# A change to a kernel

A Trainium2 kernel in raw Bass. Each change is traced through the code before it is run; then its result is given, and at the end why.

## The inputs

From the reference program:

~~~python
kernel_name = 'mk_rec_standalone_d1_rec_r8_6dc839'
~~~

The reference program's inputs, by name, type and shape:

~~~text
r_Xi: int32 [2048, 32]
L0_rec_Xv: float32 [2048, 32, 1]
L0_rec_tables: float32 [32, 6250, 64]
L0_rec_Wqkv: float32 [3, 192, 64]
L0_rec_bqkv: float32 [3, 192]
L0_rec_Wo: float32 [3, 64, 64]
L0_rec_bo: float32 [3, 64]
L0_rec_Wr: float32 [64, 64]
L0_rec_br: float32 [64]
L0_rec_gamma: float32 [64]
L0_rec_beta: float32 [64]
L0_rec_Wf: float32 [2048, 1]
L0_rec_bf: float32 [1]
L0_rec_W1: float32 [2048, 1024]
L0_rec_b1: float32 [1024]
L0_rec_W2: float32 [1024, 512]
L0_rec_b2: float32 [512]
L0_rec_Wd: float32 [512, 1]
L0_rec_bd: float32 [1]
~~~

## The kernel

This version passes the check below. Parts that the changes do not touch are left out, as marked.

~~~python
from contextlib import ExitStack
import concourse.bass as bass
from concourse import mybir
F32 = mybir.dt.float32
BF16 = mybir.dt.bfloat16
I32 = mybir.dt.int32
ALU = mybir.AluOpType
ACT = mybir.ActivationFunctionType
AX = mybir.AxisListType
B, F, V, E, H, L = 2048, 32, 6250, 64, 4, 3
HD = E // H
D1, D2 = 1024, 512
P = 128
NJ = B // P
NDG = NJ // 2
PAIRS = 16
TOK = PAIRS * F
NT = B // (2 * PAIRS)
PB = P // PAIRS
PQ = PAIRS // 4
# ... lines 21 to 27 stand in the diff
EPS = 1e-5
SCALE = 1.0 / float(HD) ** 0.5
VC = E + H
def build(nc, Xi, Xv, tables, WqkvT, bqkv, WoT, bo, WrT, br, gamma, beta, Wf, bf,
          W1, b1, W2, b2, Wd, bd, ident_in, out):
    xT_dram = nc.dram_tensor("xT_scratch", (NT, P, TOK), F32, kind="Internal").ap()
    v_dram = nc.dram_tensor("v_scratch", (2, P, TOK), F32, kind="Internal").ap()
    with ExitStack() as ctx:
        def sb(name, shape, dt=F32, to=ctx):
            return to.enter_context(nc.sbuf_tensor(name, shape, dt))
        def sem(name):
            return ctx.enter_context(nc.semaphore(name))
        bank = [ctx.enter_context(nc.psum_tensor(f"bank{i}", [P, 512], F32)) for i in range(8)]
        ident = sb("ident", [P, P])
        dnn = sb("dnn", [P, NJ])
        wd_b = sb("wd_b", [P, D2])
        misc_loaded = sem("misc_loaded")
        phase_one(nc, ctx, sb, sem, bank, ident, dnn, wd_b, misc_loaded, xT_dram,
                  Xi, Xv, tables, W1, b1, W2, b2, Wd, ident_in)
        phase_two(nc, ctx, sb, sem, bank, ident, dnn, xT_dram, v_dram,
                  WqkvT, bqkv, WoT, bo, WrT, br, gamma, beta, Wf, bf, bd, out)
def phase_one(nc, ctx, sb, sem, bank, ident, dnn, wd_b, misc_loaded, xT_dram,
              Xi, Xv, tables, W1, b1, W2, b2, Wd, ident_in):
    with ExitStack() as ph:
# ... lines 52 to 58 left out
        xi = s1("xi", [P, NJ * F], I32)
        base = s1("base", [P, NJ * F], I32)
        neg = s1("neg", [P, NJ * F], I32)
        xv = s1("xv", [P, NJ * F])
        idx = [s1(f"idx{u}", [P, 2 * F], I32) for u in range(2)]
        emb = [s1(f"emb{u}", [P, 2, F, E]) for u in range(2)]
        pairs = s1("pairs", [P, F, 2, E])
        xt = s1("xt", [P, P, F])
        et = [s1(f"et{g}", [P, KC, P]) for g in range(2)]
        turn = s1("turn", [1, 1])
# ... lines 69 to 72 left out
        logit = s1("logit", [P, 1])
# ... lines 74 to 99 left out
        def _(sp):
            sp.dma_start(xi[:], Xi.rearrange("(p j) f -> p (j f)", j=NJ)).then_inc(setup_loaded, 16)
            sp.dma_start(xv[:], Xv.rearrange("(p j) f o -> p (j f o)", j=NJ)).then_inc(setup_loaded, 16)
            sp.dma_start(ident[:], ident_in).then_inc(setup_loaded, 16)
            sp.dma_start(b1r[:], b1.rearrange("(o n) -> o n", o=1)).then_inc(w_loaded, 16)
            sp.dma_start(b2r[:], b2.rearrange("(o n) -> o n", o=1)).then_inc(w_loaded, 16)
            sp.dma_start(wd_b[:], Wd.rearrange("n o -> (n o)").partition_broadcast(P)).then_inc(w_loaded, 16)
            sp.dma_start(w1[:], W1.rearrange("(c p) n -> p c n", p=P)).then_inc(w_loaded, 16)
            sp.dma_start(w2[:], W2.rearrange("(c p) n -> p c n", p=P)).then_inc(w_loaded, 16)
            with sp.Fori(0, NDG // 2) as k:
                for u in range(2):
                    sp.wait_ge(xt_banks, 2 + 8 * (2 * k + u + 1))
                    sp.dma_start(xT_dram[bass.ds((2 * k + u) * PB, PB)].rearrange("t p c -> p t c"),
                                 xt[:, :, :].rearrange("p (t a) f -> p t (a f)", t=PB)
                                 ).then_inc(xt_stored, 16)
            sp.wait_ge(xt_stored, 16 * NDG)
        @block.gpsimd
        def _(pool):
            pool.iota(base[:], [[0, NJ], [V, F]], base=0, channel_multiplier=0).then_inc(base_ready, 1)
            pool.memset(turn[:], 0.0).then_inc(base_ready, 1)
# ... lines 120 to 122 left out
            for u in range(2):
                gather(nc, pool, u, u, idx, xi, idx_cur, emb, rows, gathered, turn, gather_turn)
            with pool.Fori(1, NDG // 2) as k:
                for u in range(2):
                    pool.wait_ge(gathered[u], 32 * F * k)
                    pool.wait_ge(emb_read, 2 * k + u - 1)
                    gather(nc, pool, 2 * k + u, u, idx, xi, idx_cur, emb, rows, gathered, turn, gather_turn)
        @block.vector
        def _(dve):
# ... lines 132 to 134 left out
            dve.tensor_scalar(neg[:], xi[:], 0.0, float(V), ALU.is_lt, ALU.mult).then_inc(idx_all, 1)
            dve.wait_ge(idx_all, 1)
            dve.tensor_tensor(neg[:], xi[:], neg[:], ALU.add).then_inc(idx_all, 1)
# ... lines 138 to 140 left out
            dve.tensor_tensor(xi[:], neg[:], base[:], ALU.add).then_inc(idx_all, 1)
            dve.wait_ge(w_loaded, 80)
            with dve.Fori(0, NDG // 2) as k:
                for u in range(2):
                    d = 2 * k + u
                    dve.wait_ge(gathered[u], 32 * F * (k + 1))
                    xvd = xv[:, bass.ds(d * 2 * F, 2 * F)].rearrange("p (n o) -> p n o", o=1)\
                        .to_broadcast([P, 2 * F, E])
                    dve.wait_ge(xt_turned, 8 * d)
                    dve.tensor_tensor(pairs[:].rearrange("p f g e -> p g f e"), emb[u][:],
                                      xvd.rearrange("p (g f) e -> p g f e", g=2), ALU.mult).then_inc(pairs_ready, 1)
                    dve.wait_ge(pairs_ready, d + 1)
                    flat = emb[u][:, :, :, :].rearrange("p g f e -> p (g f) e")
                    dve.tensor_tensor(flat, flat, xvd, ALU.mult).then_inc(emb_scaled, 1)
                    for g in range(2):
                        j = 2 * d + g
                        for c in range(4):
                            dve.wait_ge(et_turned, 4 * j + c + 1)
                            dve.tensor_copy(et[g][:, 4 * c:4 * c + 4, :],
                                            bank[2 + c % 2][:, :].rearrange("p (a b) -> p a b", a=4)
                                            ).then_inc(et_copied, 1)
                    for g in range(2):
                        j = 2 * d + g
                        for c in range(2):
                            dve.wait_ge(h1t_turned, 2 * j + c + 1)
                            dve.tensor_copy(h1t[:, 4 * c:4 * c + 4, :],
                                            bank[2 + c][:, :].rearrange("p (a b) -> p a b", a=4)
                                            ).then_inc(h1t_copied, 1)
                        dve.wait_ge(h2_relu, j + 1)
                        dve.tensor_tensor_reduce(h2w[:], h2[:], wd_b[:], 1.0, 0.0, ALU.mult, ALU.add,
                                                 logit[:]).then_inc(dnn_done, 1)
                        dve.wait_ge(dnn_done, j + 1)
                        dve.tensor_copy(dnn[:, bass.ds(j, 1)], logit[:]).then_inc(dnn_stored, 1)
                        dve.wait_ge(dnn_stored, j + 1)
        @block.scalar
        def _(act):
            act.wait_ge(ones_ready, 1)
            act.activation(h2[0:1, 0:P], ones1[:], ACT.Copy).then_inc(xt_banks, 2)
            with act.Fori(0, NDG // 2) as k:
                for u in range(2):
                    d = 2 * k + u
                    act.wait_ge(xt_stored, 16 * d)
                    for c in range(8):
                        act.wait_ge(xt_turned, 8 * d + c + 1)
                        act.activation(xt[:, :, 4 * c:4 * c + 4].rearrange("p a f -> p f a"),
                                       bank[c % 2][:, :].rearrange("p (f a) -> p f a", f=4),
                                       ACT.Copy).then_inc(xt_banks, 1)
                    for g in range(2):
                        j = 2 * d + g
                        for n in range(2):
# ... lines 191 to 193 left out
                            act.activation(h1[:, 512 * n:512 * n + 512], bank[4 + n][:, :],
                                           ACT.Relu).then_inc(h1_relu, 1)
                        act.wait_ge(h2_done, j + 1)
                        act.wait_ge(dnn_done, j)
                        act.activation(h2[:], bank[6][:, :], ACT.Relu).then_inc(h2_relu, 1)
        @block.tensor
        def _(pe):
# ... lines 201 to 203 left out
            with pe.Fori(0, NDG // 2) as k:
                for u in range(2):
                    d = 2 * k + u
                    pe.wait_ge(pairs_ready, d + 1)
                    for c in range(8):
                        pe.wait_ge(xt_banks, 8 * d + c + 1)
                        for i in range(4):
                            last = pe.transpose(bank[c % 2][:, P * i:P * i + P],
                                                pairs[:, 4 * c + i, :, :], ident[:])
                        last.then_inc(xt_turned, 1)
                    for g in range(2):
                        j = 2 * d + g
                        pe.wait_ge(emb_scaled, d + 1)
                        for c in range(4):
                            if c >= 2:
                                pe.wait_ge(et_copied, 4 * j + c - 1)
                            elif g == 1:
# ... lines 221 to 223 left out
                            for i in range(4):
                                m = 4 * c + i
                                last = pe.transpose(bank[2 + c % 2][:, P * i:P * i + P],
                                                    emb[u][:, g, 2 * m:2 * m + 2, :], ident[:])
                            last.then_inc(et_turned, 1)
                        if g == 1:
                            pe.transpose(bank[7][:, 0:P], ident[:], ident[:]).then_inc(emb_read, 1)
                    for g in range(2):
# ... lines 232 to 237 left out
                        for n in range(2):
                            cols = slice(512 * n, 512 * n + 512)
                            pe.matmul(bank[4 + n][:, :], ones1[:], b1r[:, cols], start=True, stop=False)
                            for c in range(KC):
                                last = pe.matmul(bank[4 + n][:, :], et[g][:, c, :], w1[:, c, cols],
                                                 start=False, stop=(c == KC - 1))
                            last.then_inc(h1_done, 1)
# ... lines 245 to 247 left out
                        for c in range(2):
                            for i in range(4):
                                m = 4 * c + i
                                last = pe.transpose(bank[2 + c][:, P * i:P * i + P],
                                                    h1[:, P * m:P * m + P], ident[:])
                            last.then_inc(h1t_turned, 1)
                        pe.wait_ge(h2_relu, j)
                        pe.matmul(bank[6][:, :], ones1[:], b2r[:], start=True, stop=False)
                        pe.wait_ge(h1t_copied, 2 * j + 2)
                        for c in range(KC2):
                            last = pe.matmul(bank[6][:, :], h1t[:, c, :], w2[:, c, :],
                                             start=False, stop=(c == KC2 - 1))
                        last.then_inc(h2_done, 1)
def gather(nc, pool, d, u, idx, xi, idx_cur, emb, rows, gathered, turn, gather_turn):
    pool.tensor_copy(idx[u][:], xi[:, bass.ds(d * 2 * F, 2 * F)]).then_inc(idx_cur, 1)
    pool.wait_ge(idx_cur, d + 1)
    pool.tensor_tensor(turn[:], turn[:], turn[:], ALU.mult).then_inc(gather_turn, 1)
    for g in range(2):
        for f in range(F):
            pool.indirect_dma_start(emb[u][:, g, f, :], None, rows,
                                    bass.IndirectOffsetOnAxis(idx[u][:, g * F + f:g * F + f + 1], 0)
                                    ).then_inc(gathered[u], 16)
def phase_two(nc, ctx, sb, sem, bank, ident, dnn, xT_dram, v_dram,
              WqkvT, bqkv, WoT, bo, WrT, br, gamma, beta, Wf, bf, bd, out):
    w = sb("w", [P, L, 5 * P])
# ... lines 273 to 281 stand in the diff
    wf = sb("wf", [P, F])
    bfd = sb("bfd", [P, 2])
    bias_f = sb("bias_f", [3, L, 2, 512])
    bias_t = sb("bias_t", [3, L, 2, 512])
    part = [sb(f"bias_part{i}", [3, L, 2, 512], BF16) for i in range(3)]
    bias3 = sb("bias3", [3, L, 2, 512], BF16)
    ones3 = sb("ones3", [3, P], BF16)
# ... lines 289 to 300 stand in the diff
    smax = sb("smax", [P, 2, PAIRS])
    s = sb("s", [P, 2, PAIRS, F])
    pr = sb("pr", [P, 2, PAIRS * F])
    pt = [sb(f"pt{i}", [P, 2, PAIRS * F]) for i in range(2)]
    rden = sb("rden", [P, 2 * PQ, H])
    on = sb("on", [P, 2 * PQ, E])
    ot = sb("ot", [P, TOK])
    y = sb("y", [P, 2 * PQ, E])
    ysum = sb("ysum", [P, 2 * PQ])
    cen = sb("cen", [P, 2 * PQ, E])
    sq = sb("sq", [P, 2 * PQ, E])
    sqs = sb("sqs", [P, 2 * PQ])
    var = sb("var", [P, 2 * PQ])
    rstd = sb("rstd", [P, 2 * PQ])
    xn = sb("xn", [P, 2 * PQ, E])
# ... lines 316 to 323 stand in the diff
    x_loaded = [sem(f"x_loaded{i}") for i in range(INFLIGHT)]
    v_stored = [sem(f"v_stored{i}") for i in range(2)]
    v_loaded = [sem(f"v_loaded{i}") for i in range(2)]
    def after(b, k, per=1):
        return (b + 1) * per + BODY * per * k
    def after2(b, k, per):
        return (b // 2 + 1) * per + BODY // 2 * per * k
    def over_slots(eng, stages):
        for m in range(LEAD):
            stages(m, 0)
# ... lines 334 to 340 stand in the diff
    block = ctx.enter_context(nc.Block())
    @block.sync
    def _(sp):
        sp.wait_ge(S["consts_zeroed"], 1)
        for l in range(L):
            for g in range(2):
                rows = slice(E * g, E * g + E)
                for col, part_w in ((QC, WqkvT[l, :, 0:E]), (KCOL, WqkvT[l, :, E:2 * E]),
                                    (VR, WqkvT[l, :, 2 * E:3 * E]), (VR + P, WrT), (OC, WoT[l])):
                    sp.dma_start(w[rows, l, col + E * g:col + E * g + E], part_w).then_inc(S["consts_loaded"], 16)
                with nc.allow_non_contiguous_dma(reason="64 bias values"):
                    sp.dma_start(bq[rows, l:l + 1], bqkv[l, 0:E].rearrange("(e o) -> e o", o=1)).then_inc(S["consts_loaded"], 16)
                    sp.dma_start(bk[rows, l:l + 1], bqkv[l, E:2 * E].rearrange("(e o) -> e o", o=1)).then_inc(S["consts_loaded"], 16)
            for a in range(2):
                for g in range(2):
                    for o, src in ((0, bqkv[l, 2 * E:3 * E]), (P, br)):
                        c0 = 256 * a + o + E * g
                        sp.dma_start(bias_f[:, l, 0, c0:c0 + E], src.partition_broadcast(3)).then_inc(S["consts_loaded"], 16)
            for a in range(8):
                sp.dma_start(bias_f[:, l, 1, E * a:E * a + E], bo[l].partition_broadcast(3)).then_inc(S["consts_loaded"], 16)
        with nc.allow_non_contiguous_dma(reason="small constants"):
            for g in range(2):
                rows = slice(E * g, E * g + E)
                sp.dma_start(gam[rows, :], gamma.rearrange("(e o) -> e o", o=1)).then_inc(S["consts_loaded"], 16)
                sp.dma_start(bet[rows, :], beta.rearrange("(e o) -> e o", o=1)).then_inc(S["consts_loaded"], 16)
                sp.dma_start(wf[rows, :], Wf.rearrange("(f e) o -> e (f o)", e=E)).then_inc(S["consts_loaded"], 16)
            sp.dma_start(bfd[:, 0:1], bf.partition_broadcast(P)).then_inc(S["consts_loaded"], 16)
            sp.dma_start(bfd[:, 1:2], bd.partition_broadcast(P)).then_inc(S["consts_loaded"], 16)
        def load_x(b, k):
            i = b % INFLIGHT
            turn = b // BODY
            if k is not 0 or b >= INFLIGHT:
                sp.wait_ge(S["vr_done"], after(b - INFLIGHT, k))
            sp.dma_start(x[i][:], xT_dram[bass.ds((turn + k) * INFLIGHT + i, 1)].rearrange("t p c -> (t p) c")
                         if k is not 0 else xT_dram[turn * INFLIGHT + i]).then_inc(x_loaded[i], 16)
        def stages(m, k):
# ... lines 377 to 389 stand in the diff
                                 src[h]).then_inc(v_loaded[i], 16)
        for b in range(2):
            load_x(b, 0)
        over_slots(sp, stages)
        sp.wait_ge(S["res_step"], 3)
        sp.dma_start(out.rearrange("(p j) o -> p (j o)", j=NJ), res[:]).then_inc(S["out_stored"], 16)
        sp.wait_ge(S["out_stored"], 16)
    n_consts = 16 * (L * (2 * 7 + 8 + 8) + 6 + 2)
    @block.gpsimd
    def _(pool):
        pool.memset(w[:], 0.0).then_inc(S["consts_zeroed"], 1)
        pool.memset(mhalf[:], -0.5).then_inc(S["ones_set"], 1)
        pool.memset(turn[:], 0.0).then_inc(S["ones_set"], 1)
        pool.wait_ge(S["ones_set"], 2)
        pool.wait_ge(S["consts_ready"], 1)
# ... lines 405 to 417 stand in the diff
        over_slots(pool, stages)
    @block.scalar
# ... lines 420 to 485 stand in the diff
        for i in range(2):
            dve.memset(vbd[i][:, :, :, :], 0.0).then_inc(S["vbd_zeroed"], 1)
        dve.wait_ge(S["vbd_zeroed"], 2)
        for i in range(2):
            for h in range(H):
                last = dve.memset(vbd[i][F * h:F * h + F, :, E + h:E + h + 1, :], 1.0)
        last.then_inc(S["vbd_ready"], 1)
        dve.tensor_reduce(gmask[:], ident[:].rearrange("p (g c) -> p g c", g=2), AX.X, ALU.add).then_inc(S["bias_step"], 1)
# ... lines 494 to 503 stand in the diff
        dve.wait_ge(S["bias_step"], 8)
        dve.tensor_copy(part[1][:], bias_t[:]).then_inc(S["bias_step"], 1)
        dve.wait_ge(S["bias_step"], 9)
        dve.tensor_tensor(part[2][:], bias_t[:], part[1][:], ALU.subtract).then_inc(S["bias_step"], 1)
        dve.tensor_scalar(bias3[:], part[0][:], ident[0:3, 0:1], None, ALU.mult).then_inc(S["bias_step"], 1)
        for i in range(1, 3):
            dve.wait_ge(S["bias_step"], 10 + i)
            dve.scalar_tensor_tensor(bias3[:].rearrange("p l a c -> p (l a c)"),
                                     part[i][:].rearrange("p l a c -> p (l a c)"), ident[0:3, i:i + 1],
# ... lines 513 to 579 stand in the diff
                if n >= 1:
                    dve.wait_ge(S["ot_done"], after(n - 1, k))
                for a in range(2):
                    last = dve.reciprocal(rden[:, PQ * a:PQ * a + PQ, :],
                                          bank[6 + a][:, 0:4 * VC].rearrange("p (a c) -> p a c", a=4)[:, :, E:VC])
                last.then_inc(S["rden_ready"], 1)
                dve.wait_ge(S["rden_ready"], after(n, k))
                for a in range(2):
                    last = dve.tensor_tensor(
                        on[:, PQ * a:PQ * a + PQ, :].rearrange("p a (h d) -> p a h d", h=H),
                        bank[6 + a][:, 0:4 * VC].rearrange("p (a c) -> p a c", a=4)[:, :, 0:E]
                        .rearrange("p a (h d) -> p a h d", h=H),
# ... lines 592 to 615 stand in the diff
            dve.wait_ge(S["res_step"], i + 1)
            dve.tensor_scalar(res[:], res[:], bfd[:, i:i + 1], None, ALU.add).then_inc(S["res_step"], 1)
    @block.tensor
    def _(pe):
        pe.wait_ge(S["consts_ready"], 1)
# ... lines 621 to 682 stand in the diff
                        for g in range(2):
                            c = VC * (2 * (a % 2) + g)
                            i = 2 * pair + g
                            last = pe.matmul(bank[6 + a // 2][F * p4:F * p4 + F, c:c + VC],
                                             pt[n % 2][:, i // 16, F * (i % 16):F * (i % 16) + F],
                                             vbd[n % 2][:, p4, :, PQ * g + a], start=True, stop=True)
# ... lines 689 to 704 stand in the diff
def kernel(**inputs):
    import numpy as np
    import concourse.bacc as bacc
    from concourse.bass_utils import run_bass_kernel_spmd as run
    def n(name):
        return np.asarray(inputs["L0_rec_" + name])
    arrays = {
        "Xi": np.ascontiguousarray(inputs["r_Xi"]),
        "Xv": n("Xv"), "tables": n("tables"),
        "WqkvT": np.ascontiguousarray(n("Wqkv").transpose(0, 2, 1)),
        "bqkv": n("bqkv"),
        "WoT": np.ascontiguousarray(n("Wo").transpose(0, 2, 1)),
        "bo": n("bo"),
        "WrT": np.ascontiguousarray(n("Wr").T),
        "br": n("br"), "gamma": n("gamma"), "beta": n("beta"),
        "Wf": n("Wf"), "bf": n("bf"), "W1": n("W1"), "b1": n("b1"),
        "W2": n("W2"), "b2": n("b2"), "Wd": n("Wd"), "bd": n("bd"),
        "ident": np.eye(P, dtype=np.float32),
# ... lines 723 to 730 left out
~~~

## The check

Each version is built for the chip and then run in the instruction-level simulator with its race detector on. The run must end, and the outputs must be finite and agree with the reference within bounds. A version can fail by a data race, a semaphore race, a deadlock, NaN or inf, wrong values, a read of memory that it has not written, or a refusal by the build. The simulator fills memory that was never written with NaN and refuses most reads of bytes that still belong to an earlier tile.

## Change 1, to the kernel above

~~~diff
--- before.py
+++ after.py
@@ -21,7 +21,7 @@
 SLOTS = NT * L
 INFLIGHT = 4
 BODY = INFLIGHT * L
-LEAD = 4
+LEAD = 5
 TURNS = (SLOTS - LEAD) // BODY
 KC = F * E // P
 KC2 = D1 // P
@@ -273,9 +273,9 @@
     QC, KCOL, VR, OC = 0, P, 2 * P, 4 * P
     bq = sb("bq", [P, L])
     bk = sb("bk", [P, L])
-    bqs = sb("bqs", [P, L])
-    bkm = sb("bkm", [P, L, 2])
+    bqm = sb("bqm", [P, L, 2])
     gmask = sb("gmask", [P, 2])
+    qmask = sb("qmask", [P, 2])
     hmask = sb("hmask", [P, H])
     gam = sb("gam", [P, 1])
     bet = sb("bet", [P, 1])
@@ -289,12 +289,12 @@
     mhalf = sb("mhalf", [P, 2 * PQ])
     turn = sb("turn2", [1, 1])
     x = [sb(f"x{i}", [P, TOK]) for i in range(INFLIGHT)]
-    xf = sb("xf", [P, PAIRS, F])
+    xf = [sb(f"xf{i}", [P, PAIRS, F]) for i in range(2)]
     xw = sb("xw", [P, PAIRS, F])
     z = sb("z", [P, NT * PAIRS])
-    q = sb("q", [P, TOK])
-    qbd = [sb(f"qbd{i}", [P, PAIRS, H, F]) for i in range(2)]
-    kbd = [sb(f"kbd{i}", [P, 2, TOK]) for i in range(2)]
+    kt = sb("kt", [P, TOK])
+    qg = [sb(f"qg{i}", [P, PAIRS, 2, F]) for i in range(2)]
+    kh = [sb(f"kh{i}", [P, PAIRS, H, F]) for i in range(2)]
     v = [sb(f"v{i}", [P, E, 2, PQ]) for i in range(2)]
     vbd = [sb(f"vbd{i}", [P, 4, VC, 2 * PQ]) for i in range(2)]
     r = [sb(f"r{i}", [P, PQ, P]) for i in range(4)]
@@ -316,8 +316,8 @@
     res = sb("res", [P, NJ])
     names = """consts_zeroed consts_loaded wf_loaded ones_set bias_step consts_ready vbd_zeroed vbd_ready
         k_done q_done vr_done s_done0 s_done1 pv_done ot_done o_done xt_done
-        k_ready q_ready qbd_turn qbd_ready r_ready v_ready ot_ready x_ready
-        max_step s_sub0 s_sub1 exp_done0 exp_done1 pt_ready0 pt_ready1
+        k_ready q_ready kh_turn kh_ready r_ready v_ready ot_ready x_ready
+        max_step s_sub0 s_sub1 exp_done0 exp_done1 pt_turned0 pt_turned1 pt_ready0 pt_ready1
         rden_ready on_ready y_sum_ready y_ready ysum_ready cen_ready sq_ready sqs_ready var_ready
         rstd_ready xn_ready xw_ready z_ready att_done res_step out_stored""".split()
     S = {n: sem(n) for n in names}
@@ -334,7 +334,7 @@
         with eng.Fori(0, TURNS) as k:
             for m in range(LEAD, LEAD + BODY):
                 stages(m, k)
-        for m in range(LEAD + BODY * TURNS, SLOTS + 3):
+        for m in range(LEAD + BODY * TURNS, SLOTS + 4):
             stages(m, 0)
     def live(n):
         return 0 <= n < SLOTS
@@ -377,13 +377,14 @@
             n = m + 2
             if live(n) and (n % BODY) < INFLIGHT:
                 load_x(n, k)
-            if live(m):
-                i = m % 2
-                if m < 2:
+            if live(m - 1):
+                n = m - 1
+                i = n % 2
+                if n < 2:
                     sp.wait_ge(S["vbd_ready"], 1)
-                sp.wait_ge(S["v_ready"], after(m, k))
+                sp.wait_ge(S["v_ready"], after(n, k))
                 sp.dma_start(v_dram[i], v[i][:, :, :, :].rearrange("p e g a -> p (e g a)")).then_inc(v_stored[i], 16)
-                sp.wait_ge(v_stored[i], after2(m, k, 16))
+                sp.wait_ge(v_stored[i], after2(n, k, 16))
                 src = v_dram[i].rearrange("(a t) (h c) -> h t a c", a=4, h=H)
                 for h in range(H):
                     sp.dma_start(vbd[i][F * h:F * h + F, :, HD * h:HD * h + HD, :].rearrange("t a d c -> t a (d c)"),
@@ -405,13 +406,14 @@
         def stages(m, k):
             if live(m):
                 i = m % 2
-                pool.wait_ge(S["q_ready"], after(m, k))
+                pool.wait_ge(S["k_ready"], after(m, k))
                 if m >= 2:
                     pool.wait_ge(S["s_done1"], after(m - 2, k))
-                pool.tensor_tensor(turn[:], turn[:], turn[:], ALU.mult).then_inc(S["qbd_turn"], 1)
+                pool.tensor_tensor(turn[:], turn[:], turn[:], ALU.mult).then_inc(S["kh_turn"], 1)
                 for h in range(H):
-                    last = pool.tensor_scalar(qbd[i][:, :, h, :], q[:].rearrange("p (a f) -> p a f", f=F), hmask[:, h:h + 1], 1.0, ALU.mult, ALU.mult)
-                last.then_inc(S["qbd_ready"], 1)
+                    last = pool.tensor_scalar(kh[i][:, :, h, :], kt[:].rearrange("p (a f) -> p a f", f=F),
+                                              hmask[:, h:h + 1], 1.0, ALU.mult, ALU.mult)
+                last.then_inc(S["kh_ready"], 1)
             if live(m - 3):
                 pool.wait_ge(S["var_ready"], after(m - 3, k))
                 pool.tensor_tensor(rstd[:], var[:], mhalf[:], ALU.pow).then_inc(S["rstd_ready"], 1)
@@ -420,66 +422,73 @@
     def _(act):
         act.wait_ge(S["consts_ready"], 1)
         def stages(m, k):
+            if live(m - 1):
+                n = m - 1
+                act.wait_ge(S["vr_done"], after(n, k))
+                if n >= 2:
+                    act.wait_ge(v_stored[n % 2], after2(n - 2, k, 16))
+                    act.wait_ge(S["pv_done"], after(n - 2, k))
+                for a in range(2):
+                    last = act.activation(v[n % 2][:, :, :, 2 * a:2 * a + 2].rearrange("p e g a -> p a g e"),
+                                          bank[2 + a][:, :].rearrange("p (a c) -> p a c", a=2)[:, :, 0:P]
+                                          .rearrange("p a (g e) -> p a g e", g=2), ACT.Copy)
+                last.then_inc(S["v_ready"], 1)
+                if n >= 4:
+                    act.wait_ge(S["y_sum_ready"], after(n - 4, k))
+                for a in range(2):
+                    last = act.activation(r[n % 4][:, 2 * a:2 * a + 2, :],
+                                          bank[2 + a][:, :].rearrange("p (a c) -> p a c", a=2)[:, :, P:2 * P], ACT.Relu)
+                last.then_inc(S["r_ready"], 1)
+            if live(m - 4):
+                n = m - 4
+                act.wait_ge(S["xt_done"], after(n, k))
+                if n % BODY // INFLIGHT == L - 1:
+                    act.wait_ge(S["xw_ready"], 1 + INFLIGHT * (n // BODY + k) + n % INFLIGHT)
+                    dst = xf[n % 2][:, :, :].rearrange("p a f -> p (a f)")
+                else:
+                    dst = x[n % INFLIGHT][:]
+                act.activation(dst, bank[1][:, :], ACT.Identity, bias=bet[:, 0:1], scale=gam[:, 0:1]).then_inc(S["x_ready"], 1)
+            if live(m - 1):
+                exp(m - 1, k, 0)
             if live(m - 3):
                 act.wait_ge(S["ot_done"], after(m - 3, k))
                 if m >= 4:
                     act.wait_ge(S["o_done"], after(m - 4, k))
                 act.activation(ot[:], bank[0][:, :], ACT.Copy).then_inc(S["ot_ready"], 1)
+            if live(m - 1):
+                exp(m - 1, k, 1)
             if live(m):
                 l = m % BODY // INFLIGHT
                 act.wait_ge(S["k_done"], after(m, k))
+                if m >= 1:
+                    act.wait_ge(S["kh_ready"], after(m - 1, k))
+                act.activation(kt[:], bank[1][:, :], ACT.Identity, bias=bk[:, l:l + 1]).then_inc(S["k_ready"], 1)
+                act.wait_ge(S["q_done"], after(m, k))
                 if m >= 2:
                     act.wait_ge(S["s_done1"], after(m - 2, k))
                 for g in range(2):
-                    last = act.activation(kbd[m % 2][:, g, :], bank[1][:, :], ACT.Identity,
-                                          bias=bkm[:, l, g:g + 1], scale=gmask[:, g:g + 1])
-                last.then_inc(S["k_ready"], 1)
-            if live(m - 1):
-                act.wait_ge(S["s_sub0"], after(m - 1, k))
-                if m >= 2:
-                    act.wait_ge(S["pt_ready0"], after(m - 2, k))
-                act.activation(pr[:, 0, :], s[:, 0, :, :].rearrange("p a b -> p (a b)"), ACT.Exp).then_inc(S["exp_done0"], 1)
-            if live(m):
-                act.wait_ge(S["q_done"], after(m, k))
-                if m >= 1:
-                    act.wait_ge(S["qbd_ready"], after(m - 1, k))
-                act.activation(q[:], bank[0][:, :], ACT.Identity, bias=bqs[:, l:l + 1], scale=SCALE).then_inc(S["q_ready"], 1)
-            if live(m - 1):
-                act.wait_ge(S["s_sub1"], after(m - 1, k))
-                if m >= 2:
-                    act.wait_ge(S["pt_ready1"], after(m - 2, k))
-                act.activation(pr[:, 1, :], s[:, 1, :, :].rearrange("p a b -> p (a b)"), ACT.Exp).then_inc(S["exp_done1"], 1)
+                    last = act.activation(qg[m % 2][:, :, g, :], bank[0][:, :].rearrange("p (a f) -> p a f", f=F),
+                                          ACT.Identity, bias=bqm[:, l, g:g + 1], scale=qmask[:, g:g + 1])
+                last.then_inc(S["q_ready"], 1)
+            if live(m - 1):
+                turned(m - 1, k, 0)
             if live(m - 3):
                 act.wait_ge(S["cen_ready"], after(m - 3, k))
                 if m >= 4:
                     act.wait_ge(S["sqs_ready"], after(m - 4, k))
                 act.activation(sq[:, :, :], cen[:, :, :], ACT.Square).then_inc(S["sq_ready"], 1)
-            if live(m):
-                act.wait_ge(S["vr_done"], after(m, k))
-                if m >= 4:
-                    act.wait_ge(S["y_sum_ready"], after(m - 4, k))
-                for n in range(2):
-                    last = act.activation(r[m % 4][:, 2 * n:2 * n + 2, :],
-                                          bank[2 + n][:, :].rearrange("p (a c) -> p a c", a=2)[:, :, P:2 * P], ACT.Relu)
-                last.then_inc(S["r_ready"], 1)
-            if live(m - 3):
-                n = m - 3
-                last_layer = n % BODY // INFLIGHT == L - 1
-                act.wait_ge(S["xt_done"], after(n, k))
-                if last_layer:
-                    if n >= BODY:
-                        if n % INFLIGHT == 0:
-                            act.wait_ge(S["xw_ready"], INFLIGHT * (n // BODY + k))
-                        else:
-                            act.wait_ge(S["xw_ready"], INFLIGHT * (n // BODY + k) + n % INFLIGHT)
-                    elif n % INFLIGHT:
-                        act.wait_ge(S["xw_ready"], INFLIGHT * k + n % INFLIGHT)
-                    elif k is not 0:
-                        act.wait_ge(S["xw_ready"], INFLIGHT * k)
-                    dst = xf[:, :, :].rearrange("p a f -> p (a f)")
-                else:
-                    dst = x[n % INFLIGHT][:]
-                act.activation(dst, bank[1][:, :], ACT.Identity, bias=bet[:, 0:1], scale=gam[:, 0:1]).then_inc(S["x_ready"], 1)
+            if live(m - 1):
+                turned(m - 1, k, 1)
+        def exp(n, k, a):
+            act.wait_ge(S[f"s_sub{a}"], after(n, k))
+            if n >= 1:
+                act.wait_ge(S[f"pt_turned{a}"], after(n - 1, k))
+            act.activation(pr[:, a, :], s[:, a, :, :].rearrange("p a b -> p (a b)"), ACT.Exp).then_inc(S[f"exp_done{a}"], 1)
+        def turned(n, k, a):
+            act.wait_ge(S[f"pt_turned{a}"], after(n, k))
+            if n >= 2 and a == 0:
+                act.wait_ge(S["pv_done"], after(n - 2, k))
+            act.activation(pt[n % 2][:, a, :], bank[4 + a][:, :], ACT.Copy).then_inc(S[f"pt_ready{a}"], 1)
         over_slots(act, stages)
     @block.vector
     def _(dve):
@@ -494,10 +503,11 @@
         dve.tensor_reduce(hmask[:], ident[:].rearrange("p (g h d) -> p h g d", g=2, h=H), AX.XY, ALU.add).then_inc(S["bias_step"], 1)
         dve.memset(ones3[:], 1.0).then_inc(S["bias_step"], 1)
         dve.wait_ge(S["consts_loaded"], n_consts)
-        dve.tensor_scalar(bqs[:], bq[:], SCALE, None, ALU.mult).then_inc(S["bias_step"], 1)
+        dve.wait_ge(S["bias_step"], 3)
+        dve.tensor_scalar(qmask[:], gmask[:], SCALE, None, ALU.mult).then_inc(S["bias_step"], 1)
         dve.wait_ge(S["bias_step"], 4)
         for g in range(2):
-            dve.tensor_scalar(bkm[:, :, g], bk[:], gmask[:, g:g + 1], None, ALU.mult).then_inc(S["bias_step"], 1)
+            dve.tensor_scalar(bqm[:, :, g], bq[:], qmask[:, g:g + 1], None, ALU.mult).then_inc(S["bias_step"], 1)
         dve.tensor_copy(part[0][:], bias_f[:]).then_inc(S["bias_step"], 1)
         dve.wait_ge(S["bias_step"], 7)
         dve.tensor_tensor(bias_t[:], bias_f[:], part[0][:], ALU.subtract).then_inc(S["bias_step"], 1)
@@ -513,67 +523,41 @@
                                      bias3[:].rearrange("p l a c -> p (l a c)"),
                                      ALU.mult, ALU.add).then_inc(S["bias_step"], 1)
         dve.wait_ge(S["bias_step"], 13)
+        for i in range(2):
+            dve.memset(xf[i][:], 0.0).then_inc(S["xw_ready"], 1)
+        dve.memset(rden[:], 0.0).then_inc(S["z_ready"], 1)
         dve.memset(z[:], 0.0).then_inc(S["consts_ready"], 1)
         dve.wait_ge(S["consts_ready"], 1)
+        def maximum(n, k, a):
+            dve.wait_ge(S[f"s_done{a}"], after(n, k))
+            scores = bank[4 + a][:, :].rearrange("p (a b) -> p a b", b=F)
+            dve.tensor_reduce(smax[:, a, :], scores, AX.X, ALU.max).then_inc(S["max_step"], 1)
+            dve.wait_ge(S["max_step"], after(n, k, 2) - 1 + a)
+            if n >= 1:
+                dve.wait_ge(S[f"exp_done{a}"], after(n - 1, k))
+            dve.tensor_tensor(s[:, a, :, :], scores,
+                              smax[:, a, :].rearrange("p (a o) -> p a o", o=1).to_broadcast([P, PAIRS, F]),
+                              ALU.subtract).then_inc(S[f"s_sub{a}"], 1)
+        def logit(n, k):
+            t = INFLIGHT * (n // BODY + k) + n % INFLIGHT
+            dve.wait_ge(S["x_ready"], after(n, k))
+            dve.wait_ge(S["z_ready"], t + 1)
+            dve.tensor_tensor(xw[:], xf[n % 2][:], wf[:].rearrange("p (o f) -> p o f", o=1).to_broadcast([P, PAIRS, F]),
+                              ALU.mult).then_inc(S["xw_ready"], 1)
+            dve.wait_ge(S["xw_ready"], t + 3)
+            cols = bass.ds(t * PAIRS, PAIRS) if k is not 0 else slice(t * PAIRS, (t + 1) * PAIRS)
+            dve.tensor_reduce(z[:, cols], xw[:], AX.X, ALU.add).then_inc(S["z_ready"], 1)
         def stages(m, k):
-            if live(m - 1):
-                for n in range(2):
-                    dve.wait_ge(S[f"s_done{n}"], after(m - 1, k))
-                    scores = bank[4 + n][:, :].rearrange("p (a b) -> p a b", b=F)
-                    dve.tensor_reduce(smax[:, n, :], scores, AX.X, ALU.max).then_inc(S["max_step"], 1)
-                    dve.wait_ge(S["max_step"], after(m - 1, k, 2) - 1 + n)
-                    if m >= 2:
-                        dve.wait_ge(S[f"exp_done{n}"], after(m - 2, k))
-                    dve.tensor_tensor(s[:, n, :, :], scores,
-                                      smax[:, n, :].rearrange("p (a o) -> p a o", o=1).to_broadcast([P, PAIRS, F]),
-                                      ALU.subtract).then_inc(S[f"s_sub{n}"], 1)
-            if live(m - 3):
-                n = m - 3
-                dve.wait_ge(S["o_done"], after(n, k))
-                dve.wait_ge(S["r_ready"], after(n, k))
-                dve.tensor_tensor(y[:].rearrange("p a e -> p (a e)"), bank[6][:, :],
-                                  r[n % 4][:].rearrange("p a c -> p (a c)"), ALU.add).then_inc(S["y_sum_ready"], 1)
-                dve.wait_ge(S["y_sum_ready"], after(n, k))
-                dve.tensor_scalar(y[:], y[:], 0.0, None, ALU.max).then_inc(S["y_ready"], 1)
-                dve.wait_ge(S["y_ready"], after(n, k))
-                dve.tensor_reduce(ysum[:], y[:], AX.X, ALU.add).then_inc(S["ysum_ready"], 1)
-                dve.wait_ge(S["ysum_ready"], after(n, k))
-                dve.scalar_tensor_tensor(cen[:], ysum[:].rearrange("p (a o) -> p a o", o=1).to_broadcast([P, 2 * PQ, E]),
-                                         -1.0 / E, y[:], ALU.mult, ALU.add).then_inc(S["cen_ready"], 1)
-            if live(m - 1):
-                dve.wait_ge(S["exp_done0"], after(m - 1, k))
-                if m >= 3:
-                    dve.wait_ge(S["pv_done"], after(m - 3, k))
-                dve.transpose(pt[(m - 1) % 2][:, 0, :], pr[:, 0, :]).then_inc(S["pt_ready0"], 1)
-            if live(m - 3):
-                n = m - 3
-                dve.wait_ge(S["sq_ready"], after(n, k))
-                dve.tensor_reduce(sqs[:], sq[:], AX.X, ALU.add).then_inc(S["sqs_ready"], 1)
-                dve.wait_ge(S["sqs_ready"], after(n, k))
-                if n >= 1:
-                    dve.wait_ge(S["rstd_ready"], after(n - 1, k))
-                dve.tensor_scalar(var[:], sqs[:], 1.0 / E, EPS, ALU.mult, ALU.add).then_inc(S["var_ready"], 1)
-            if live(m - 1):
-                dve.wait_ge(S["exp_done1"], after(m - 1, k))
-                dve.transpose(pt[(m - 1) % 2][:, 1, :], pr[:, 1, :]).then_inc(S["pt_ready1"], 1)
-            if live(m - 3):
-                n = m - 3
+            if live(m - 4):
+                n = m - 4
                 dve.wait_ge(S["rstd_ready"], after(n, k))
                 if n >= 1:
                     dve.wait_ge(S["xt_done"], after(n - 1, k))
                 dve.tensor_tensor(xn[:], cen[:], rstd[:].rearrange("p (a o) -> p a o", o=1).to_broadcast([P, 2 * PQ, E]),
                                   ALU.mult).then_inc(S["xn_ready"], 1)
-            if live(m - 4) and (m - 4) % BODY // INFLIGHT == L - 1:
-                n = m - 4
-                t1 = INFLIGHT * (n // BODY + k) + n % INFLIGHT + 1
-                dve.wait_ge(S["x_ready"], after(n, k))
-                if n >= BODY or k is not 0 or n % INFLIGHT:
-                    dve.wait_ge(S["z_ready"], t1 - 1)
-                dve.tensor_tensor(xw[:], xf[:], wf[:].rearrange("p (o f) -> p o f", o=1).to_broadcast([P, PAIRS, F]),
-                                  ALU.mult).then_inc(S["xw_ready"], 1)
-                dve.wait_ge(S["xw_ready"], t1)
-                cols = bass.ds((t1 - 1) * PAIRS, PAIRS) if k is not 0 else slice((t1 - 1) * PAIRS, t1 * PAIRS)
-                dve.tensor_reduce(z[:, cols], xw[:], AX.X, ALU.add).then_inc(S["z_ready"], 1)
+            if live(m - 1):
+                maximum(m - 1, k, 0)
+                maximum(m - 1, k, 1)
             if live(m - 2):
                 n = m - 2
                 dve.wait_ge(S["pv_done"], after(n, k))
@@ -592,24 +576,31 @@
                         rden[:, PQ * a:PQ * a + PQ, :].rearrange("p a (h o) -> p a h o", o=1).to_broadcast([P, PQ, H, HD]),
                         ALU.mult)
                 last.then_inc(S["on_ready"], 1)
-            if live(m):
-                dve.wait_ge(S["vr_done"], after(m, k))
-                dve.wait_ge(S["r_ready"], after(m, k))
-                if m >= 2:
-                    dve.wait_ge(v_stored[m % 2], after2(m - 2, k, 16))
-                for n in range(2):
-                    last = dve.tensor_copy(v[m % 2][:, :, :, 2 * n:2 * n + 2].rearrange("p e g a -> p a g e"),
-                                           bank[2 + n][:, :].rearrange("p (a c) -> p a c", a=2)[:, :, 0:P]
-                                           .rearrange("p a (g e) -> p a g e", g=2))
-                last.then_inc(S["v_ready"], 1)
+            if live(m - 3):
+                n = m - 3
+                dve.wait_ge(S["o_done"], after(n, k))
+                dve.wait_ge(S["r_ready"], after(n, k))
+                dve.tensor_tensor(y[:].rearrange("p a e -> p (a e)"), bank[0][:, :],
+                                  r[n % 4][:].rearrange("p a c -> p (a c)"), ALU.add).then_inc(S["y_sum_ready"], 1)
+                dve.wait_ge(S["y_sum_ready"], after(n, k))
+                dve.tensor_scalar(y[:], y[:], 0.0, None, ALU.max).then_inc(S["y_ready"], 1)
+                dve.wait_ge(S["y_ready"], after(n, k))
+                dve.tensor_reduce(ysum[:], y[:], AX.X, ALU.add).then_inc(S["ysum_ready"], 1)
+                dve.wait_ge(S["ysum_ready"], after(n, k))
+                dve.scalar_tensor_tensor(cen[:], ysum[:].rearrange("p (a o) -> p a o", o=1).to_broadcast([P, 2 * PQ, E]),
+                                         -1.0 / E, y[:], ALU.mult, ALU.add).then_inc(S["cen_ready"], 1)
+            if live(m - 5) and (m - 5) % BODY // INFLIGHT == L - 1:
+                logit(m - 5, k)
+            if live(m - 3):
+                n = m - 3
+                dve.wait_ge(S["sq_ready"], after(n, k))
+                dve.tensor_reduce(sqs[:], sq[:], AX.X, ALU.add).then_inc(S["sqs_ready"], 1)
+                dve.wait_ge(S["sqs_ready"], after(n, k))
+                if n >= 1:
+                    dve.wait_ge(S["rstd_ready"], after(n - 1, k))
+                dve.tensor_scalar(var[:], sqs[:], 1.0 / E, EPS, ALU.mult, ALU.add).then_inc(S["var_ready"], 1)
         over_slots(dve, stages)
-        n = SLOTS - 1
-        dve.wait_ge(S["x_ready"], n + 1)
-        dve.wait_ge(S["z_ready"], NT - 1)
-        dve.tensor_tensor(xw[:], xf[:], wf[:].rearrange("p (o f) -> p o f", o=1).to_broadcast([P, PAIRS, F]),
-                          ALU.mult).then_inc(S["xw_ready"], 1)
-        dve.wait_ge(S["xw_ready"], NT)
-        dve.tensor_reduce(z[:, (NT - 1) * PAIRS:NT * PAIRS], xw[:], AX.X, ALU.add).then_inc(S["z_ready"], 1)
+        logit(SLOTS - 1, 0)
         dve.wait_ge(S["att_done"], 1)
         dve.tensor_tensor(res[:], bank[2][:, 0:NJ], dnn[:], ALU.add).then_inc(S["res_step"], 1)
         for i in range(2):
@@ -621,62 +612,43 @@
         def stages(m, k):
             if live(m - 1):
                 n = m - 1
-                pe.wait_ge(S["qbd_ready"], after(n, k))
-                pe.wait_ge(S["k_ready"], after(n, k))
+                pe.wait_ge(S["q_ready"], after(n, k))
+                pe.wait_ge(S["kh_ready"], after(n, k))
                 for a in range(2):
                     if n >= 1:
-                        pe.wait_ge(S[f"s_sub{a}"], after(n - 1, k))
+                        pe.wait_ge(S[f"pt_ready{a}"], after(n - 1, k))
                     for i in range(8):
-                        c = F * (8 * a + i)
-                        last = pe.matmul(bank[4 + a][:, 64 * i:64 * i + 64], qbd[n % 2][:, 8 * a + i, :, :],
-                                         kbd[n % 2][:, :, c:c + F], start=True, stop=True)
+                        pair = 8 * a + i
+                        last = pe.matmul(bank[4 + a][E * (i % 2):E * (i % 2) + E, P * (i // 2):P * (i // 2) + P],
+                                         qg[n % 2][:, pair, :, :], kh[n % 2][:, pair, :, :], start=True, stop=True)
                     last.then_inc(S[f"s_done{a}"], 1)
+            if live(m - 4):
+                n = m - 4
+                pe.wait_ge(S["xn_ready"], after(n, k))
+                if m - 1 < SLOTS:
+                    pe.wait_ge(S["k_ready"], after(m - 1, k))
+                elif n >= 1:
+                    pe.wait_ge(S["x_ready"], after(n - 1, k))
+                for a in range(PQ):
+                    last = pe.transpose(bank[1][:, P * a:P * a + P], xn[:, 2 * a:2 * a + 2, :], ident[:])
+                last.then_inc(S["xt_done"], 1)
             if live(m - 3):
                 n = m - 3
                 pe.wait_ge(S["on_ready"], after(n, k))
-                if n >= 0 and live(m - 1):
+                if m - 1 < SLOTS:
                     pe.wait_ge(S["q_ready"], after(m - 1, k))
+                else:
+                    pe.wait_ge(S["y_sum_ready"], after(n - 1, k))
                 for a in range(PQ):
                     last = pe.transpose(bank[0][:, P * a:P * a + P], on[:, 2 * a:2 * a + 2, :], ident[:])
                 last.then_inc(S["ot_done"], 1)
-            if live(m):
-                l = m % BODY // INFLIGHT
-                xs = x[m % INFLIGHT]
-                if l == 0:
-                    pe.wait_ge(x_loaded[m % INFLIGHT], 16 * (m // BODY + 1 + k))
-                if m >= 4:
-                    pe.wait_ge(S["x_ready"], after(m - 4, k))
-                pe.matmul(bank[1][:, :], w[:, l, KCOL:KCOL + P], xs[:], start=True, stop=True).then_inc(S["k_done"], 1)
-            if live(m - 3):
-                n = m - 3
-                ln = n % BODY // INFLIGHT
-                pe.wait_ge(S["ot_ready"], after(n, k))
-                for a in range(PQ):
-                    pe.matmul(bank[6][:, P * a:P * a + P], ones3[:], bias3[:, ln, 1, P * a:P * a + P],
-                              start=True, stop=False)
-                    last = pe.matmul(bank[6][:, P * a:P * a + P], ot[:, P * a:P * a + P], w[:, ln, OC:OC + P],
-                                     start=False, stop=True)
-                last.then_inc(S["o_done"], 1)
-            if live(m):
-                pe.matmul(bank[0][:, :], w[:, l, QC:QC + P], xs[:], start=True, stop=True).then_inc(S["q_done"], 1)
-                if m >= 1:
-                    pe.wait_ge(S["v_ready"], after(m - 1, k))
-                    pe.wait_ge(S["r_ready"], after(m - 1, k))
-                for n in range(2):
-                    for a in range(2):
-                        c = P * (2 * n + a)
-                        pe.matmul(bank[2 + n][:, 256 * a:256 * a + 256], ones3[:],
-                                  bias3[:, l, 0, 256 * a:256 * a + 256], start=True, stop=False)
-                        last = pe.matmul(bank[2 + n][:, 256 * a:256 * a + 256], xs[:, c:c + P],
-                                         w[:, l, VR:VR + 256], start=False, stop=True)
-                last.then_inc(S["vr_done"], 1)
             if live(m - 2):
                 n = m - 2
                 pe.wait_ge(S["pt_ready0"], after(n, k))
                 pe.wait_ge(S["pt_ready1"], after(n, k))
                 pe.wait_ge(v_loaded[n % 2], after2(n, k, 64))
                 if n >= 1:
-                    pe.wait_ge(S["y_sum_ready"], after(n - 1, k))
+                    pe.wait_ge(S["on_ready"], after(n - 1, k))
                 for a in range(PQ):
                     for p4 in range(4):
                         pair = 4 * a + p4
@@ -689,16 +661,49 @@
                 last.then_inc(S["pv_done"], 1)
             if live(m - 3):
                 n = m - 3
-                pe.wait_ge(S["xn_ready"], after(n, k))
-                if live(m):
-                    pe.wait_ge(S["k_ready"], after(m, k))
-                elif n >= 1:
-                    pe.wait_ge(S["x_ready"], after(n - 1, k))
+                ln = n % BODY // INFLIGHT
+                pe.wait_ge(S["ot_ready"], after(n, k))
                 for a in range(PQ):
-                    last = pe.transpose(bank[1][:, P * a:P * a + P], xn[:, 2 * a:2 * a + 2, :], ident[:])
-                last.then_inc(S["xt_done"], 1)
+                    pe.matmul(bank[0][:, P * a:P * a + P], ones3[:], bias3[:, ln, 1, P * a:P * a + P],
+                              start=True, stop=False)
+                    last = pe.matmul(bank[0][:, P * a:P * a + P], ot[:, P * a:P * a + P], w[:, ln, OC:OC + P],
+                                     start=False, stop=True)
+                last.then_inc(S["o_done"], 1)
+            if live(m):
+                l = m % BODY // INFLIGHT
+                xs = x[m % INFLIGHT]
+                if l == 0:
+                    pe.wait_ge(x_loaded[m % INFLIGHT], 16 * (m // BODY + 1 + k))
+                if m >= 4:
+                    pe.wait_ge(S["x_ready"], after(m - 4, k))
+                elif m >= 1:
+                    pe.wait_ge(S["k_ready"], after(m - 1, k))
+                pe.matmul(bank[1][:, :], w[:, l, KCOL:KCOL + P], xs[:], start=True, stop=True).then_inc(S["k_done"], 1)
+                if m >= 3:
+                    pe.wait_ge(S["y_sum_ready"], after(m - 3, k))
+                elif m >= 1:
+                    pe.wait_ge(S["q_ready"], after(m - 1, k))
+                pe.matmul(bank[0][:, :], w[:, l, QC:QC + P], xs[:], start=True, stop=True).then_inc(S["q_done"], 1)
+            if live(m - 1):
+                n = m - 1
+                for a in range(2):
+                    pe.wait_ge(S[f"exp_done{a}"], after(n, k))
+                    for i in range(4):
+                        last = pe.transpose(bank[4 + a][:, P * i:P * i + P], pr[:, a, P * i:P * i + P], ident[:])
+                    last.then_inc(S[f"pt_turned{a}"], 1)
+            if live(m):
+                if m >= 1:
+                    pe.wait_ge(S["r_ready"], after(m - 1, k))
+                for n in range(2):
+                    for a in range(2):
+                        c = P * (2 * n + a)
+                        pe.matmul(bank[2 + n][:, 256 * a:256 * a + 256], ones3[:],
+                                  bias3[:, l, 0, 256 * a:256 * a + 256], start=True, stop=False)
+                        last = pe.matmul(bank[2 + n][:, 256 * a:256 * a + 256], xs[:, c:c + P],
+                                         w[:, l, VR:VR + 256], start=False, stop=True)
+                last.then_inc(S["vr_done"], 1)
         over_slots(pe, stages)
-        pe.wait_ge(S["z_ready"], NT)
+        pe.wait_ge(S["z_ready"], NT + 1)
         for d in range(NDG):
             last = pe.matmul(bank[2][:, 2 * d:2 * d + 2], z[:, P * d:P * d + P], gmask[:], start=True, stop=True)
         last.then_inc(S["att_done"], 1)
~~~

### Trace

1. Hunks in order.
 - LEAD goes 4→5.
 - bqs/bkm become bqm, and qmask is added.
 - xf is doubled; q/qbd/kbd become kt/qg/kh.
 - pt_turned0/1 and kh_* semaphores are added; the tail runs to SLOTS+4.
 - SP stores v one stage later. Pool masks k instead of q.
 - ACT takes over the v copy and the masked q, moves the x writeback to m-4, and gains the copy of transposed probabilities.
 - DVE loses the transpose and the v copy, gains `maximum` and `logit`; xw_ready and z_ready start with offsets.
 - PE writes scores as 64x128 blocks, transposes pr into banks 4/5, puts o in bank 0, and moves xt to m-4.

2. Trip counts. NT=64, SLOTS=192, BODY=12, TURNS=(192-5)//12=15. Lead is m=0..4, the loop m=5..16 with k=0..14, the tail m=185..195. The stages at m-4 reach slot 191 at m=195. `logit(m-5)` reaches 190, and `logit(SLOTS-1, 0)` adds 191. In the loop the smallest m-4 is 1, m-3 is 2 and m-1 is 4, so the guards `n >= 1`, `n >= 2` and `n >= 4` hold on every trip. Parity and mod 4 survive since BODY is 12.

3. Loads of x. n=m+2 with n%12<4 gives m=10..13, b=12..15, tile (1+k)*4+i. The last trip gives tiles 60..63; lead loads 2 and 3; the tail loads none. The wait is vr_done(b-4), the last reader of that x buffer. Layer-2 output goes to xf, so it cannot hit the load.

4. Are the scores right? lhsT `qg[..., pair, :, :]` is (g, fq), M=64; rhs kh is (h, fk), N=128. Output rows are 64*(i%2)+32g+fq, columns 128*(i//2)+32h+fk. qmask keeps group g's rows, hmask head h's, so each product is one head of one group. The SCALE factor is in both qmask and bqm (bq*qmask). All 128 partitions and 512 columns are written. Output starts are partition 0 or 64, and no group accumulates, so clearing bits is harmless.

5. After exp, `pe.transpose(bank[4 + a][:, P * i:P * i + P], pr[...])` gives rows (h, fk), column 128*i4+64*i2+32g+fq = 64*pairlocal+32g+fq. PV reads `pt[n % 2][:, i // 16, F * (i % 16)...]` with i=2*pair+g, the same column. Exp inputs are at most 0, so no inf enters the identity product.

6. Banks 4/5. scores(n) wait pt_ready{a}(n-1), after ACT's read. DVE reads after s_done(n). The transpose waits exp_done(n), behind s_sub(n). ACT reads after pt_turned(n). The cycle is closed. pr is rewritten after pt_turned(n-1), s after exp_done(n-1), pt[n%2] after pv_done(n-2).

7. Bank 0 now carries q, ot and o. At stage m: ot(m-3) waits q_ready(m-1); o(m-3) waits ot_ready(m-3); q(m) waits y_sum_ready(m-3). For m=1,2 the wait is q_ready(m-1). At m=192, ot(189) waits q_ready(191); at m=193, ot(190) waits y_sum_ready(189), the last reader. Each o column block opens with its bias matmul and finishes before the next start, so clearing bits bank-wide loses no open sum.

8. Bank 1: xt(m-4) waits k_ready(m-1), k(m) waits x_ready(m-4); m=1..3 use k_ready(m-1). Tail m=193 has xt(189) waiting x_ready(188). Banks 2/3: vr(m) waits only r_ready(m-1), and v_ready was removed. Could the v read still be running? Both reads are now on ACT, a strict FIFO queue, with v issued before r, and r_ready sits on the final activation. Banks 6/7: pv(n) waits on_ready(n-1), behind both DVE reads.

9. v path. ACT waits v_stored(n-2) and pv_done(n-2) before writing v. SP waits v_ready(n), stores, waits v_stored, then loads vbd. pv_done(n-2) therefore stands before the vbd overwrite, and also implies v_loaded(n-2), so v_dram[i] has been read. after2 gives 16*(n//2+1) and 64*(n//2+1), matching one store and four loads per use. r[n%4] waits y_sum_ready(n-4).

10. kt is rewritten after kh_ready(m-1); qg and kh after s_done1(m-2), the last score matmul of that slot, since matmuls complete in order. GpSimd reads only SBUF.

11. xf counts. Memsets bring xw_ready to 2, and logit t brings it to t+3. ACT waits t+1: for t=0 that is the memset of xf[0], for t=1 that of xf[1], for t≥2 logit t-2, the previous reader of the same half. z_ready starts at 1 (rden memset), so t+1 means reduce t-1 finished with xw. Final value is 65 = NT+1, which PE waits for. All increments come from DVE alone.

12. bias_step: gmask, hmask, ones3 make 3; qmask 4; bqm 5 and 6; part[0] 7. Waits 3, 4 and 7 match, and bias3 still ends at 13.

13. Deadlock, one middle stage m. PE scores(m-1) need q_ready and kh_ready of m-1, both earlier stages. DVE xn(m-4) needs rstd(m-4) from Pool stage m-1, whose var comes from DVE stage m-1. PE xt, ot and pv(m-2) follow; pt_ready(m-2) came in ACT stage m-1. ACT passes v/r (vr_done(m-1)), x_ready, exp 0 (DVE `maximum`), then ot_ready. PE o then runs; DVE, past on(m-2), does y(m-3). PE does k, then q. ACT exp 1 needs s_sub1, already issued before DVE's on. ACT k, q; PE turns both halves; ACT turned 0, then sq (cen ready), then turned 1; DVE sqs ends. vr(m) needs r_ready(m-1), given at ACT's start. No cycle. At m=192 to 195 the dropped stages also drop their waits.

14. Norm chain. cen(m-3) is written after xn(m-4): DVE first waits o_done(m-3), and PE waited xn_ready(m-4) before that o; sq_ready(m-4) was waited on earlier. rstd(n) needs var_ready(n), behind xn(n-1). xn waits xt_done(n-1). x[n%4] is written after xt_done(n), behind vr(n) in PE order.

15. Space: xf +2048, qg+kh+kt 26624 against q+qbd+kbd 26624; growth about 2 KiB on roughly 164 KB, far below 208 KiB. The two added semaphores stay under the 256 on the core, of which some are reserved. ACT `exp` and `turned` are defined before over_slots calls them.

16. Forecast: no fault was found. The riskiest new access is q(m) writing bank 0 just after o(m-3) was summed there; `pe.wait_ge(S["y_sum_ready"], after(m - 3, k))` closes it. The version should pass.

Verdict before the run: it passes the check (chance of passing: 90 in 100).

### Result

The version passed the check.

## Why change 1 passed

A near version deadlocked:

~~~text
DeadlockException: Deadlock detected!
simulate(): machine quiescent with 30 timeline(s) still parked — deadlock:
  Core 0: ACT waits for DVE, DVE waits for PE, PE waits for ACT.
  The program has branches, so an instruction said to be still to come may never run.
  Core 0: ACT is stuck at I-2877 (Activation, kernel.py:450): xw_ready (Sem171) is 1 and must be >=
~~~

From that version to this one:

~~~diff
--- before.py
+++ after.py
@@ -290,5 +290,5 @@
     turn = sb("turn2", [1, 1])
     x = [sb(f"x{i}", [P, TOK]) for i in range(INFLIGHT)]
-    xf = sb("xf", [P, PAIRS, F])
+    xf = [sb(f"xf{i}", [P, PAIRS, F]) for i in range(2)]
     xw = sb("xw", [P, PAIRS, F])
     z = sb("z", [P, NT * PAIRS])
@@ -445,5 +445,5 @@
                 if n % BODY // INFLIGHT == L - 1:
                     act.wait_ge(S["xw_ready"], 1 + INFLIGHT * (n // BODY + k) + n % INFLIGHT)
-                    dst = xf[:, :, :].rearrange("p a f -> p (a f)")
+                    dst = xf[n % 2][:, :, :].rearrange("p a f -> p (a f)")
                 else:
                     dst = x[n % INFLIGHT][:]
@@ -524,5 +524,6 @@
                                      ALU.mult, ALU.add).then_inc(S["bias_step"], 1)
         dve.wait_ge(S["bias_step"], 13)
-        dve.memset(xw[:], 0.0).then_inc(S["xw_ready"], 1)
+        for i in range(2):
+            dve.memset(xf[i][:], 0.0).then_inc(S["xw_ready"], 1)
         dve.memset(rden[:], 0.0).then_inc(S["z_ready"], 1)
         dve.memset(z[:], 0.0).then_inc(S["consts_ready"], 1)
@@ -542,7 +543,7 @@
             dve.wait_ge(S["x_ready"], after(n, k))
             dve.wait_ge(S["z_ready"], t + 1)
-            dve.tensor_tensor(xw[:], xf[:], wf[:].rearrange("p (o f) -> p o f", o=1).to_broadcast([P, PAIRS, F]),
+            dve.tensor_tensor(xw[:], xf[n % 2][:], wf[:].rearrange("p (o f) -> p o f", o=1).to_broadcast([P, PAIRS, F]),
                               ALU.mult).then_inc(S["xw_ready"], 1)
-            dve.wait_ge(S["xw_ready"], t + 2)
+            dve.wait_ge(S["xw_ready"], t + 3)
             cols = bass.ds(t * PAIRS, PAIRS) if k is not 0 else slice(t * PAIRS, (t + 1) * PAIRS)
             dve.tensor_reduce(z[:, cols], xw[:], AX.X, ALU.add).then_inc(S["z_ready"], 1)
~~~

The easiest place to break was the ACT writeback into `xf`, gated by `xw_ready`. ACT issues writeback n at stage n+4, before its `ot` copy. DVE issues `logit(n)` at stage n+5, after the `y` block.

The near version had one `xf` and one starting increment, so writeback t needed logit t-1. For t=0 (n=8) the memset met the wait for 1. For t=1 (n=9, m=13) ACT needed 2, which only `logit(8)` could give, also at m=13. DVE reaches that logit only after `dve.wait_ge(S["o_done"], after(n, k))` for slot 10. PE gives `o_done` only after `ot_ready` for slot 10, which ACT issues behind the blocked writeback.

The message shows `xw_ready` at 1 and ACT, DVE and PE waiting in a ring. The threshold is cut off, so slot 9 and the pair `o_done`/`ot_ready` are likely, from the code.

Here `xf = [... for i in range(2)]` and two memsets make the same wait, `1 + INFLIGHT * (n // BODY + k) + n % INFLIGHT`, mean logit t-2. For t=1 the memsets already give 2. For t=2 (m=14), logit 0 ran at stage 13. `xf[n % 2]` keeps the halves apart, since n and t share parity.

The code decides it: engines issue in order, so a wait must not need an increment queued behind work that itself needs the waiting engine's later instruction.

On a chip. No chip run of this version is shown, and a pass in the simulator leaves that open.

The trace in hindsight. The forecast was right. Step 11 decided the buffer question: it found that t+1 stands for the memsets at t=0 and 1 and for logit t-2 afterwards. Step 13's stage walk listed ACT's `x_ready` without its `xw_ready` wait, so the ring that stopped the near version was never tested; combining it with step 11 closes it, as logit t-2 sits at least one stage earlier. The passing run settles the closed doubts on banks 0 and 1, the score layout and the semaphore counts for the simulator only. No step rested on left-out lines.

To carry over. When a pipeline stage moves relative to its consumer on other in-order engines, place each cross-engine wait in its stage and queue position, and check that the buffer count lets the wait name an increment from an earlier stage rather than one queued behind the waiter's own later output.
